# A change to a kernel

A Trainium2 kernel in Tile for eight cores. Each change is traced through the code before it is run; then its result is given, and at the end why.

## The inputs

From the reference program:

~~~python
kernel_name = 'mk_sandwich_d1_jaxref_r8_aa481d'
_drawn_inputs = setup_float32
def setup_float32(seed: int=0):
    np.random.seed(seed)
    _w = jnp.asarray
    def _L0_attn_setup():
        import jax, jax.numpy as jnp
        import numpy as np
        B, N, C = (2, 256, 128)
        H = 16
        D = C // H
        key = jax.random.key(0)
        ks = jax.random.split(key, 5)
        s = 0.02
        return {'x': jax.random.normal(ks[0], (B, N, C), dtype=jnp.float32), 'qkv_w': jax.random.normal(ks[1], (C, 3 * C), dtype=jnp.float32) * s, 'qkv_b': jax.random.normal(ks[2], (3 * C,), dtype=jnp.float32) * s, 'proj_w': jax.random.normal(ks[3], (C, C), dtype=jnp.float32) * s, 'proj_b': jax.random.normal(ks[4], (C,), dtype=jnp.float32) * s}
    _L0_attn_in = _L0_attn_setup()
    def _L0_ffn_setup():
        import jax, jax.numpy as jnp
        import numpy as np
        D_IN, D_HID = (128, 512)
        def _ternary(key, shape):
            return jax.random.randint(key, shape, -1, 2).astype(jnp.float32)
        def _tlin(x, w, s):
            return jnp.einsum('bsi,oi->bso', x, w) * s
        key = jax.random.key(0)
        ks = jax.random.split(key, 12)
        inv = lambda fan: 1.0 / np.sqrt(fan).astype(np.float32)
        return {'x': jax.random.normal(ks[0], (4, 256, D_IN), dtype=jnp.float32), 'w1_w': _ternary(ks[1], (D_HID, D_IN)), 'w1_s': jax.random.uniform(ks[2], (D_HID,), dtype=jnp.float32) * inv(D_IN), 'w2_w': _ternary(ks[3], (D_HID, D_IN)), 'w2_s': jax.random.uniform(ks[4], (D_HID,), dtype=jnp.float32) * inv(D_IN), 'h1_w': _ternary(ks[5], (D_HID, D_HID)), 'h1_s': jax.random.uniform(ks[6], (D_HID,), dtype=jnp.float32) * inv(D_HID), 'h2_w': _ternary(ks[7], (D_HID, D_HID)), 'h2_s': jax.random.uniform(ks[8], (D_HID,), dtype=jnp.float32) * inv(D_HID), 'w3_w': _ternary(ks[9], (D_IN, D_HID)), 'w3_s': jax.random.uniform(ks[10], (D_IN,), dtype=jnp.float32) * inv(D_HID)}
    _L0_ffn_in = _L0_ffn_setup()
    _d = {'L0_attn_x': _L0_attn_in['x'], 'L0_attn_qkv_w': _L0_attn_in['qkv_w'], 'L0_attn_qkv_b': _L0_attn_in['qkv_b'], 'L0_attn_proj_w': _L0_attn_in['proj_w'], 'L0_attn_proj_b': _L0_attn_in['proj_b'], 'L0_ffn_w1_w': _L0_ffn_in['w1_w'], 'L0_ffn_w1_s': _L0_ffn_in['w1_s'], 'L0_ffn_w2_w': _L0_ffn_in['w2_w'], 'L0_ffn_w2_s': _L0_ffn_in['w2_s'], 'L0_ffn_h1_w': _L0_ffn_in['h1_w'], 'L0_ffn_h1_s': _L0_ffn_in['h1_s'], 'L0_ffn_h2_w': _L0_ffn_in['h2_w'], 'L0_ffn_h2_s': _L0_ffn_in['h2_s'], 'L0_ffn_w3_w': _L0_ffn_in['w3_w'], 'L0_ffn_w3_s': _L0_ffn_in['w3_s']}
    _x0 = _d['L0_attn_x']
    _d['L0_attn_x'] = jax.random.normal(jax.random.fold_in(jax.random.key(0), 1), (16, 512, 128), dtype=_x0.dtype)
    del _x0
    return _d
def setup_float32(seed=0):
    import zlib
    import numpy as np
    out = dict(_drawn_inputs(seed))
    spreads = {}
    factors = {}
    for name, (base, spread) in spreads.items():
        noise = np.random.default_rng([zlib.crc32(name.encode()), seed]).standard_normal(out[name].shape)
        drawn = base * np.exp(spread * noise) if base else spread * noise
        out[name] = jnp.asarray(drawn.astype(out[name].dtype))
    for name, factor in factors.items():
        out[name] = (out[name] * factor).astype(out[name].dtype)
    return out
def setup_inputs():
    return {k: jnp.asarray(v).astype(jnp.bfloat16) for k, v in setup_float32(0).items()}
~~~

## The kernel

This version passes the check below. Parts that the changes do not touch are left out, as marked.

~~~python
import numpy as np
import concourse.bass as bass
import concourse.tile as tile
from concourse import mybir
from concourse.libnrt import PhysicalAddress
from concourse.replica_groups import get_cc_xor_peer_info
from concourse.libnrt import get_dma_mask_from_physical, logical_to_physical_core_id
from concourse.masks import make_identity
F32 = mybir.dt.float32
BF = mybir.dt.bfloat16
I32 = mybir.dt.int32
AF = mybir.ActivationFunctionType
OP = mybir.AluOpType
ET = mybir.EngineType
AX = mybir.AxisListType
P = 128
C = 128
H = 16
D = 8
EPS = 1e-5
SCALE = float(D) ** -0.5
# ... lines 22 to 28 stand in the diff
        self.deps = [d for d in deps if d is not None]
        self.frees = list(frees)
# ... lines 31 to 37 stand in the diff
    def add(self, *a, **k):
        op = Op(*a, **k)
        op.id = len(self.ops)
        self.ops.append(op)
        return op
# ... lines 43 to 49 stand in the diff
        banks = [()] * n
        wait = [len(o.deps) for o in self.ops]
        users = [[] for _ in range(n)]
        for o in self.ops:
            for d in o.deps:
                users[d.id].append(o)
        pending = {}
        def admit(o):
            e = o.eng[0]
# ... lines 59 to 65 stand in the diff
                admit(o)
        order = []
        while pending:
            tail = self.last is not None and end[self.last.id] is not None
            cand = {}
            got = {}
            for r, o in pending.values():
                start = r
                for e in o.eng:
                    if free[e] > start:
                        start = free[e]
                if o.need:
                    if o.need not in got:
                        got[o.need] = self.pick(o.need, avail, tail)
                    bk = got[o.need]
# ... lines 81 to 88 stand in the diff
                first = min(c)[0]
                x = min((y for y in c if y[0] <= first + 120), key=lambda y: (y[1], y[0], y[2]))
                limit = x[0] + (x[3].dur + x[3].cols * 0.7) * 0.6
                soon = [y for y in c if y[1] < x[1] - 5 and y[0] < limit]
                if soon:
# ... lines 94 to 98 left out
            start, _, k, o = pick
            del pending[k]
            if o.need:
                banks[k] = got[o.need]
                for b in banks[k]:
                    avail[b] = None
            dur = o.dur
            e = o.eng[0]
            if o.table and o.table != table:
                table = o.table
# ... lines 109 to 122 stand in the diff
                if not wait[u.id]:
                    admit(u)
        if len(order) < n:
            return None
        return end, order, banks
    def run(self, t0, prio=None):
        end, order, banks = self.plan(t0, prio or [o.prio for o in self.ops])
        for o in order:
            o.banks = banks[o.id]
        for o in order:
            o.fn(*([o.banks] if o.need else []))
    @staticmethod
    def pick(need, avail, tail):
        if need == "pair2":
            ks = sorted((k for k in range(3) if avail[2 * k] is not None and avail[2 * k + 1] is not None),
                        key=lambda k: max(avail[2 * k], avail[2 * k + 1]))
# ... lines 139 to 141 left out
        kind, n = need
        pool = (6, 7) if kind == "m" and not tail else range(8)
        bs = sorted((b for b in pool if avail[b] is not None), key=lambda b: avail[b])
        if kind == "m" and tail and len(bs) < 4:
# ... lines 146 to 149 left out
def kernel(tc, ins, outs):
    nc = tc.nc
    x_in = ins["L0_attn_x"]
    out = outs[0]
    import contextlib
    es = contextlib.ExitStack()
    with es:
# ... lines 157 to 163 stand in the diff
        solo = [psum.tile([P, 512], F32, name=f"solo{k}", offset=2048 * k) for k in range(8)]
        def bank(b, shape=None, dt=F32):
            v = early[b - 8][:] if b >= 8 else solo[b][:]
            if dt == BF:
                v = v.bitcast(BF)
# ... lines 169 to 174 left out
            return v[:, 0:size].rearrange(f"p ({' '.join(names)}) -> p {' '.join(names)}", **dict(zip(names[1:], shape[1:])))
        es.enter_context(tc.manual_schedule(engines={ET.Activation, ET.PE, ET.DVE, ET.Pool}))
        x_sb = [cst.tile([P, 2, 2, C], BF, name=f"x{b}") for b in range(2)]
        wqkv = cst.tile([P, 384], BF, name="wqkv")
        brow0 = cst.tile([1, 384], BF, name="brow0")
        bvB = cst.tile([P, 128], BF, name="bvB")
        pbB = cst.tile([P, 128], BF, name="pbB")
        projw = cst.tile([P, 128], BF, name="projw")
# ... lines 183 to 185 left out
        nc.sync.dma_start(out=brow0[:], in_=qkvb[:].unsqueeze(0))
        nc.sync.dma_start(out=x_sb[1][:], in_=x_in[1, :, :].rearrange("(u p t) c -> p u t c", u=2, t=2))
        nc.sync.dma_start(out=bvB[:], in_=qkvb[256:384].unsqueeze(0).broadcast_to([P, 128]))
        nc.sync.dma_start(out=pbB[:], in_=ins["L0_attn_proj_b"][:].unsqueeze(0).broadcast_to([P, 128]))
        wnat = {}
        snat = {}
        for nm, o, i in (("w1", 512, 128), ("w2", 512, 128), ("h1", 512, 512), ("h2", 512, 512), ("w3", 128, 512)):
            oc = o // P
            wnat[nm] = cst.tile([P, oc, i], BF, name=f"wn_{nm}")
            snat[nm] = cst.tile([P, oc], BF, name=f"sn_{nm}")
            nc.sync.dma_start(out=wnat[nm][:], in_=ins[f"L0_ffn_{nm}_w"][:, :].rearrange("(p oc) i -> p oc i", oc=oc))
            nc.sync.dma_start(out=snat[nm][:], in_=ins[f"L0_ffn_{nm}_s"][:].rearrange("(p oc) -> p oc", oc=oc))
            if nm == "w2":
                nc.sync.dma_start(out=projw[:], in_=ins["L0_attn_proj_w"][:, :])
        ident = cst.tile([P, P], BF, name="ident")
# ... lines 201 to 206 stand in the diff
        nc.vector.memset(one_row[:], 1.0)
        epsc = cst.tile([P, 1], F32, name="epsc")
        nc.vector.memset(epsc[:], EPS)
        warm = cst.tile([1, 1], F32, name="warm")
        nc.scalar.activation(warm[:], one1[:], AF.Sqrt)
        onec = cst.tile([P, 1], BF, name="onec")
        nc.vector.memset(onec[:], 1.0)
        wqk = cst.tile([P, 2, 4, P], BF, name="wqk")
        nc.vector.memset(wqk[:], 0.0)
        brow = cst.tile([1, 2, 4, P], BF, name="brow")
        nc.vector.memset(brow[:], 0.0)
        nc.vector.memset(brow[:, 1, :, :].rearrange("p j (i e) -> p (j i) e", i=4)[:, :, D:D + 1], 1.0)
        negmax = [cst.tile([P, 4, 512], BF, name=f"negmax{b}") for b in range(2)]
        vaug = [cst.tile([P, 4, H, 32], BF, name=f"vaug{b}") for b in range(2)]
        nc.gpsimd.memset(negmax[0][:].rearrange("p j q -> p (j q)").bitcast(F32), 0.0)
        serial = [0]
        class Norm:
            def __init__(self, n):
                serial[0] += 1
                k = serial[0]
                self.n = n
                self.st = cst.tile([P, n, 6], F32, name=f"st{k}")
                self.mv = cst.tile([P, n, 2], F32, name=f"mv{k}")
                self.ve = cst.tile([P, n, 1], F32, name=f"ve{k}")
                self.r = cst.tile([P, n, 1], F32, name=f"rs{k}")
            def stats(self, srcs):
                for k, v in enumerate(srcs):
                    nc.vector.bn_stats(self.st[:, k, :], v)
                for k in range(self.n):
                    nc.vector.bn_aggr(self.mv[:, k, :], self.st[:, k, :])
            def rstd(self):
                nc.gpsimd.tensor_scalar(self.ve[:], self.mv[:, :, 1:2], EPS, None, op0=OP.add)
                nc.gpsimd.tensor_tensor(self.r[:], self.ve[:], nhalf[:, 0:self.n].unsqueeze(2), op=OP.pow)
# ... lines 240 to 247 left out
        xn = [cst.tile([P, 4, C], BF, name=f"xn{b}") for b in range(2)]
        norm0 = [(Norm(2), Norm(2)), Norm(4)]
        def ln_stats(b):
            norm0[b].stats([x_sb[b][:, u, t, :] for u in range(2) for t in range(2)])
        def ln_apply(b):
            for k in range(4):
                nc.vector.tensor_scalar(xn[b][:, k, :], x_sb[b][:, k // 2, k % 2, :], norm0[b].mean(k), norm0[b].rs(k), op0=OP.subtract, op1=OP.mult)
        def ln0_apply(h, ts=(0, 1)):
            for t in ts:
                nc.vector.tensor_scalar(xn[0][:, 2 * h + t, :], x_sb[0][:, h, t, :], norm0[0][h].mean(t), norm0[0][h].rs(t), op0=OP.subtract, op1=OP.mult)
        for h in range(2):
            norm0[0][h].stats([x_sb[0][:, h, t, :] for t in range(2)])
        wsq = cst.tile([P, 256], BF, name="wsq")
        nc.scalar.activation(wsq[:], wqkv[:, 0:256], AF.Square)
        bsq = cst.tile([1, 256], BF, name="bsq")
# ... lines 263 to 275 left out
        fill_wqk(1)
        norm0[0][1].root()
        nc.scalar.activation(warm[:], one1[:], AF.Exp)
        fill_brow(0)
# ... lines 280 to 285 stand in the diff
        hn = cst.tile([1, 32], F32, name="hn")
        norm0[0][0].invert()
        ln0_apply(0)
        nc.vector.tensor_reduce(hn[:], cps.rearrange("p (g e) -> p g e", e=D), axis=AX.X, op=OP.add)
        norm0[0][1].invert()
        hp = cst.tile([1, 16], F32, name="hp")
        nc.vector.tensor_tensor(hp[:], hn[:, 0:16], hn[:, 16:32], op=OP.mult)
        hm = cst.tile([1, 1], F32, name="hm")
        flag = cst.tile([1, 1], I32, name="flag")
        limit = (SAFE / (129.0 * SCALE)) ** 2
        bcol = cst.tile([P, 10], F32, name="bcol")
        bps = bank(7)[:, 0:10]
        qT = [[cst.tile([P, 512], BF, name=f"qT{b}{j}") for j in range(4)] for b in range(2)]
        kT = [[cst.tile([P, 512], BF, name=f"kT{b}{j}") for j in range(4)] for b in range(2)]
        xnTs = [cst.tile([P, 512], BF, name=f"xnT{b}") for b in range(2)]
        ALL = slice(0, 512)
        def turn_x(b, bk, ks=range(4)):
            tp = bank(bk, dt=BF)
            for k in ks:
                nc.tensor.transpose(tp[:, k * P:(k + 1) * P], xn[b][:, k, :], ident[:])
        def turn_x_evac(b, bk, sl=ALL):
            nc.vector.tensor_copy(xnTs[b][:, sl], bank(bk, dt=BF)[:, sl])
        def qk_mm(b, j, which, bk, sl=ALL):
            nc.tensor.matmul(bank(bk)[:, sl], lhsT=wqk[:, which, j, :], rhs=xnTs[b][:, sl], start=True, stop=True)
        def qk_evac(b, j, which, bk, act=False, slow=False, sl=ALL):
            bias = bcol[:, which * 4 + j:which * 4 + j + 1]
            dst = (qT, kT)[which][b][j]
            if act:
                nc.scalar.activation(dst[:, sl], bank(bk)[:, sl], AF.Identity, bias=bias)
            elif which == 0 and not slow:
                nc.vector.scalar_tensor_tensor(dst[:, sl], bank(bk)[:, sl], bias, negmax[b][:, j, sl], op0=OP.add, op1=OP.add)
            else:
                nc.vector.tensor_scalar(dst[:, sl], bank(bk)[:, sl], bias, None, op0=OP.add)
        dense = [cst.tile([P, 512], BF, name=f"dense{w}") for w in range(2)]
        def dense_mm(w, bk):
            nc.tensor.matmul(bank(bk), lhsT=wqkv[:, w * 128:(w + 1) * 128], rhs=xnTs[1][:], start=True, stop=True)
        def dense_evac(w, bk):
            nc.vector.tensor_scalar(dense[w][:], bank(bk), bcol[:, 8 + w:9 + w], None, op0=OP.add)
# ... lines 324 to 328 left out
        def blank(w):
            for j in range(4):
                nc.gpsimd.memset((qT, kT)[w][1][j][:].bitcast(F32), ones_pair if w else 0.0)
        def v_mm(b, bk):
            for k in range(4):
                nc.tensor.matmul(bank(bk)[:, k * P:(k + 1) * P], lhsT=xnTs[b][:, k * P:(k + 1) * P], rhs=wqkv[:, 256:384], start=True, stop=True)
        def v_evac(b, bk):
            nc.vector.tensor_tensor(
                vaug[b][:, :, :, 0:D], bank(bk, (4, H, D)),
# ... lines 338 to 367 left out
        for nm in wnat:
# ... lines 369 to 371 left out
        def scale_weight(nm, a, lo, hi):
            ws, sf = wS[nm]
            if a == 0 and lo == 0:
                nc.gpsimd.tensor_scalar(sf[:], snat[nm][:], 0.5 if nm == "w2" else 1.0, None, op0=OP.mult)
            nc.gpsimd.tensor_scalar(ws[:, a, lo:hi], wnat[nm][:, a, lo:hi], sf[:, a:a + 1], None, op0=OP.mult)
        def turn_weight(nm, g, bk):
            ws = wS[nm][0]
            oc, i = ws.shape[1], ws.shape[2]
            ic = i // P
            for n, (k, a) in enumerate([(k, a) for k in range(ic) for a in range(oc)][g * 8:g * 8 + 8]):
                src = ws[:, a, :].rearrange("p (m c) -> p c m", c=ic)[:, k, :] if ic > 1 else ws[:, a, :]
                nc.tensor.transpose(bank(bk, (8, P), BF)[:, n, :], src, ident[:])
# ... lines 384 to 387 left out
        NU = len(UNITS)
        nq = [P * len(ts) for _, _, ts in UNITS]
# ... lines 390 to 397 left out
        def scores(g, bks):
            u, j, ks = groups[g]
            b, qh, ts = UNITS[u]
            q0 = qh * 256 + ts[0] * P
            n = nq[u]
            for x, kt in enumerate(ks):
                for i in range(4):
                    nc.tensor.matmul(pair[bks[i] // 2][:, bks[i] % 2, :].rearrange("p (k q) -> p k q", q=n)[:, x, :], lhsT=kT[b][j][32 * i:32 * i + 32, kt * P:(kt + 1) * P],
                                     rhs=qT[b][j][32 * i:32 * i + 32, q0:q0 + n],
                                     start=True, stop=True, tile_position=(32 * i, 0))
        def expo(g, c, bks):
            u, j, ks = groups[g]
            pt = ptp.tile([P, 2, len(ks), nq[u]], BF, name="pt")
            nc.scalar.activation(pt[:].rearrange("p h k q -> p h (k q)"), pair[bks[2 * c] // 2][:], AF.Exp, scale=SCALE)
            pts[g, c] = pt
        def units(nm, shape, dt=BF):
            return [cst.tile([P] + shape(len(UNITS[u][2])), dt, name=f"{nm}{u}") for u in range(NU)]
        o_sb = units("o_sb", lambda n: [n, H, D])
        oT = units("oT", lambda n: [n * P])
        oU = units("oU", lambda n: [4, n * P])
        pa = units("pa", lambda n: [n, C], F32)
        x1 = units("x1", lambda n: [n, C], F32)
        xn2 = units("xn2", lambda n: [n, C])
        xn2T = units("xn2T", lambda n: [n * P])
# ... lines 422 to 427 left out
        gT = units("gT", lambda n: [4, n * P])
        hp1 = units("hp1", lambda n: [4, n * P])
        h1 = units("h1", lambda n: [4, n * P])
# ... lines 431 to 433 left out
        def nt(u):
            return range(len(UNITS[u][2]))
        def av(u, j, gs, bk):
# ... lines 437 to 447 left out
        def av_evac(u, j, bk):
            n = len(nt(u))
            po = bank(bk, (n, 4, D + 1))
            rc = rec[u][:, :, 4 * j:4 * j + 4, :]
            nc.vector.reciprocal(rc, po[:, :, :, D:D + 1])
            nc.vector.tensor_tensor(o_sb[u][:, :, 4 * j:4 * j + 4, :], po[:, :, :, 0:D], rc.broadcast_to([P, n, 4, D]), op=OP.mult)
        def avt(u, j, gs, bk):
            b = UNITS[u][0]
            for g in gs:
                for x, kt in enumerate(groups[g][2]):
                    for i in range(4):
                        nc.tensor.matmul(bank(bk)[32 * i:32 * i + 32, 0:nq[u]], lhsT=vaug[b][:, kt, 4 * j + i, :], rhs=pts[g, i // 2][:, i % 2, x, :],
                                         start=(kt == 0), stop=(kt == 3), skip_group_check=True, tile_position=(0, 32 * i))
        def avt_evac(u, j, bk):
            nc.vector.tensor_copy(oU[u][:, j, :], bank(bk)[:, 0:nq[u]])
        def turn_o(u, bk):
            tp = bank(bk, (len(nt(u)), 4, P), BF)
            for t in nt(u):
                for j in range(4):
                    nc.tensor.transpose(tp[:, t, j, :], oU[u][:, j, t * P:(t + 1) * P], ident[:])
        def turn_o_evac(u, bk):
            n = len(nt(u))
            tp = bank(bk, (n, H, 32), BF)
            nc.vector.reciprocal(rec[u][:], tp[:, :, :, D:D + 1])
            nc.vector.tensor_tensor(o_sb[u][:], tp[:, :, :, 0:D], rec[u][:].broadcast_to([P, n, H, D]), op=OP.mult)
# ... lines 473 to 475 left out
        def proj_bias(u, bk):
            for t in nt(u):
                nc.tensor.matmul(bank(bk)[:, t * P:(t + 1) * P], lhsT=one_row[:], rhs=pbB[0:1, :], start=(t == 0), stop=False, skip_group_check=True)
        def proj(u, bk, direct):
            for t in nt(u):
                nc.tensor.matmul(bank(bk)[:, t * P:(t + 1) * P], lhsT=oT[u][:, t * P:(t + 1) * P], rhs=projw[:], start=not direct, stop=True, skip_group_check=direct)
# ... lines 482 to 488 left out
        def nshift(u, nm):
            nc.gpsimd.tensor_tensor(mr[u][:], nm.mv[:, :, 0:1], nm.r[:], op=OP.mult)
            nc.gpsimd.tensor_scalar(mr[u][:], mr[u][:], -1.0, None, op0=OP.mult)
        def out_shift(u, nm):
            nm.rstd()
            nc.gpsimd.tensor_tensor(nm.ve[:], nm.mv[:, :, 0:1], nm.r[:], op=OP.mult)
            nc.gpsimd.tensor_tensor(nm.ve[:], mr[u][:], nm.ve[:], op=OP.subtract)
        def out_scale(u, nm, bk):
            for t in nt(u):
                nc.scalar.activation(y[u][:, t, :], bank(bk)[:, t * P:(t + 1) * P], AF.Identity, bias=nm.ve[:, t, :], scale=nm.rs(t))
        def out_add(u):
            nc.gpsimd.tensor_tensor(yo[u][:], y[u][:], x1[u][:], op=OP.add)
# ... lines 501 to 503 left out
        def turn2(u, src, bk):
            for t in nt(u):
                nc.tensor.transpose(bank(bk, dt=BF)[:, t * P:(t + 1) * P], src(t), ident[:])
        def turn2_evac(u, dst, bk):
            nc.vector.tensor_copy(dst[:], bank(bk, dt=BF)[:, 0:nq[u]])
# ... lines 509 to 511 left out
        def layer_in(w, u, h, bk):
            for o in range(2):
                nc.tensor.matmul(half(u, bk)[:, o, :], lhsT=wT[w][:, 0, 2 * h + o, :], rhs=xn2T[u][:], start=True, stop=True)
        def layer_h(w, src, u, h, os_, is_, bk):
            for o in os_:
                for i in is_:
                    nc.tensor.matmul(half(u, bk)[:, o, :], lhsT=wT[w][:, i, 2 * h + o, :], rhs=src[u][:, i, :],
                                     start=(i == 0 and o == 0), stop=(i == 3), skip_group_check=True)
        def out_mm(u, bk):
            for t in nt(u):
                for i in range(4):
                    nc.tensor.matmul(bank(bk)[:, t * P:(t + 1) * P], lhsT=h2[u][:, i, t * P:(t + 1) * P], rhs=wT["w3"][:, i, 0, :], start=(i == 0), stop=(i == 3))
        def out_center(u, nm, bk):
            for t in nt(u):
                nc.vector.tensor_scalar(y[u][:, t, :], bank(bk)[:, t * P:(t + 1) * P], nm.mean(t), None, op0=OP.subtract)
        def out_final(u, nm):
            for t in nt(u):
                nc.vector.scalar_tensor_tensor(yo[u][:, t, :], y[u][:, t, :], nm.rs(t), x1[u][:, t, :], op0=OP.mult, op1=OP.add)
        slots = []
        for u in range(NU):
            if UNITS[u][:2] not in slots:
                slots.append(UNITS[u][:2])
        gath = [cst.tile([P, 8, 2, C], BF, name=f"gath{s}") for s in range(len(slots))]
        def part(u, r):
# ... lines 536 to 539 left out
        def open_cc():
            cch.append(es.enter_context(tc.collective(replica_groups=[list(range(8))], shared_outs=[g[:] for g in gath], sems=NU)))
        def send(us_):
            cc = cch[0]
            for arm in tc.SwitchCoreId([ET.Pool, ET.SP], n=128):
# ... lines 545 to 547 left out
                if rank == 0:
# ... lines 549 to 552 left out
                    for s, (b, qh) in enumerate(slots):
# ... lines 554 to 557 left out
                        for u in mine:
                            nc.gpsimd.tensor_copy(part(u, 0), yo[u][:])
# ... lines 560 to 562 left out
                else:
                    mask = get_dma_mask_from_physical(arm.pa.phys, rp.phys)
                    for u in us_:
                        cc.remote_dma(part(u, rank), yo[u][:], remote_sem=cc.sems[u], pid=rp.pnc, routing_id=rp.rid, dma_engine_mask=mask)
        LO, HI = slice(0, 256), slice(256, 512)
        for s in range(2):
            for j in range(4):
# ... lines 570 to 576 stand in the diff
        nc.vector.tensor_scalar(flag[:], hm[:], limit, None, op0=OP.is_gt)
        qk_mm(0, 0, 0, 9, LO)
        qk_mm(0, 0, 1, 8, LO)
        qk_evac(0, 0, 1, 8, act=True, sl=LO)
# ... lines 581 to 586 stand in the diff
        pl = Planner()
        n = len(groups)
        def evac(src, dur, fn, prio, eng="DVE", deps=(), which=None):
            k = 0 if which is None else which
            return pl.add(eng, dur, lambda: fn(src.banks[k]), [src] + list(deps), prio, frees=[(src, which)])
# ... lines 592 to 609 stand in the diff
        for j in (2, 3):
            for w in range(2):
                plan_qk(0, j, w, [tx0], 0.4 + j)
        st1 = pl.add("DVE", 1150, lambda: ln_stats(1), [tx0], 8)
        pw1 = pl.add("POOL", 1300, norm0[1].rstd, [st1], 0)
        ap1 = pl.add("DVE", 900, lambda: ln_apply(1), [pw1], 4.5)
        def aug1():
# ... lines 617 to 633 stand in the diff
        for j in range(4):
            ready[1, j] = [settle]
        scaled = {}
        wready = {}
        def plan_weight(nm, prio, step):
            i = wnat[nm].shape[2]
# ... lines 640 to 651 stand in the diff
        plan_weight("h1", 13, 256)
        plan_weight("h2", 15.2, 256)
        plan_weight("w3", 15.3, 256)
        pl.add("POOL", 1500, open_cc, (), 12.6)
# ... lines 656 to 680 stand in the diff
        def plan_unit(u):
            late = u == z
            kind = "late" if late else "m"
            q = (2 if late else 8) + 0.1 * u
# ... lines 685 to 742 stand in the diff
                    e = pl.add("ACT", 50 + 214 * k, lambda h=h, sl=sl: nc.scalar.activation(dst[u][:, sl, :], half(u, a[h].banks[0]), AF.Gelu), [m, a[h]], pr)
                    e.table = "gelu"
                    e.frees = [(a[h], None)]
                    outs_.append(e)
                return outs_
            if u < z - 2:
                es_ = []
                for h, sl in enumerate(HALF):
# ... lines 751 to 757 stand in the diff
                    e.frees = [(a, None)]
                    es_.append(e)
                ge = pl.add("ACT", 95 + 427 * k, lambda: nc.scalar.activation(h1[u][:], hp1[u][:], AF.Gelu), es_ + [last], 15 + u)
                ge.table = "gelu"
                hs = [ge, ge]
            else:
# ... lines 764 to 781 stand in the diff
~~~

## The check

Each version is built for the chip and then run in the instruction-level simulator with its race detector on. The run must end, and the outputs must be finite and agree with the reference within bounds. A version can fail by a data race, a semaphore race, a deadlock, NaN or inf, wrong values, a read of memory that it has not written, or a refusal by the build. The simulator fills memory that was never written with NaN and refuses most reads of bytes that still belong to an earlier tile. Tile gives a tile its slot at its first write; tiles of one tag take their slots in the order in which the code first writes them, while other ready work may be reordered; a deadlock over slots is found when the kernel is built.

## Change 1, to the kernel above

~~~diff
--- before.py
+++ after.py
@@ -22,7 +22,8 @@
 SAFE = 70.0
 UNITS = ((0, 0, (0, 1)), (0, 1, (0, 1)), (1, 0, (0, 1)), (1, 1, (0,)), (1, 1, (1,)))
 class Op:
-    def __init__(self, eng, dur, fn, deps=(), prio=50, cols=0, need=None, frees=()):
+    def __init__(self, eng, dur, fn, deps=(), prio=50, cols=0, need=None, frees=(), mode=0):
+        self.mode = mode
         self.eng = eng if isinstance(eng, tuple) else (eng,)
         self.dur, self.fn, self.prio, self.need = dur, fn, prio, need
         self.cols, self.weight = cols if isinstance(cols, tuple) else (cols, cols)
@@ -31,7 +32,14 @@
         self.banks = ()
         self.table = None
 class Planner:
-    HOP = {"ACT": 230, "DVE": 130, "PE": 130, "POOL": 200, "SP": 200}
+    HOP = {
+        "ACT": {"PE": 197, "DVE": 155, "POOL": 80, "SP": 200, "ACT": 0},
+        "DVE": {"PE": 197, "ACT": 142, "POOL": 70, "SP": 200, "DVE": 60},
+        "PE": {"DVE": 149, "ACT": 190, "POOL": 80, "SP": 200, "PE": 0},
+        "POOL": {"PE": 197, "DVE": 155, "ACT": 180, "SP": 200, "POOL": 0},
+        "SP": {"PE": 200, "DVE": 200, "ACT": 200, "POOL": 200, "SP": 0},
+    }
+    TICKS = {3: 3500, 4: 2500}
     def __init__(self):
         self.ops = []
         self.last = None
@@ -43,7 +51,8 @@
     def plan(self, t0, prio):
         free = dict(t0)
         avail = [t0["PE"]] * 8
-        ticks = {}
+        ticks = dict(self.TICKS)
+        mode = 0
         table = "exp"
         n = len(self.ops)
         end = [None] * n
@@ -59,7 +68,7 @@
             hop = self.HOP[e]
             r = 0
             for d in o.deps:
-                r = max(r, end[d.id] + (hop if d.eng != o.eng else 60 if e == "DVE" else 0))
+                r = max(r, end[d.id] + hop[d.eng[0]])
             pending[o.id] = (r, o)
         for o in self.ops:
             if not wait[o.id]:
@@ -81,8 +90,8 @@
                     if bk is None:
                         continue
                     for b in bk:
-                        if avail[b] + 130 > start:
-                            start = avail[b] + 130
+                        if avail[b] > start:
+                            start = avail[b]
                 cand.setdefault(o.eng[0], []).append((start, prio[o.id], o.id, o))
             pick = None
             for c in cand.values():
@@ -109,14 +118,21 @@
                 dur += 1283
             if e == "PE":
                 t = int(start // 3413)
-                dur += o.cols * (0.513 if ticks.get(t - 1, 0) >= 3060 else 0.833)
-                ticks[t] = ticks.get(t, 0) + o.weight
+                if o.mode != mode:
+                    mode = o.mode
+                    if start - free["PE"] < 108:
+                        dur += 108 - (start - free["PE"])
+                dur += o.cols * ((0.513 if ticks.get(t - 2, 0) >= 3060 else 0.417) if ticks.get(t - 1, 0) >= 3060 else 0.833)
+                for q in range(t, int((start + dur) // 3413) + 1):
+                    part = min(start + dur, (q + 1) * 3413.0) - max(start, q * 3413.0)
+                    if part > 0:
+                        ticks[q] = ticks.get(q, 0) + o.weight * part / dur
             end[k] = start + dur
             for x in o.eng:
                 free[x] = end[k]
             for f, which in o.frees:
                 for b in ([banks[f.id][which]] if which is not None else banks[f.id]):
-                    avail[b] = end[k]
+                    avail[b] = end[k] + self.HOP["PE"][e]
             order.append(o)
             for u in users[k]:
                 wait[u.id] -= 1
@@ -157,7 +173,7 @@
         cst = es.enter_context(tc.sbuf_pool(name="cst", bufs=1))
         wk = es.enter_context(tc.sbuf_pool(name="wk", bufs=3))
         sm = es.enter_context(tc.sbuf_pool(name="sm", bufs=6))
-        ptp = es.enter_context(tc.sbuf_pool(name="ptp", bufs=8))
+        ptp = es.enter_context(tc.sbuf_pool(name="ptp", bufs=10))
         psum = es.enter_context(tc.psum_pool(name="psum", bufs=1))
         pair = [psum.tile([P, 2, 512], F32, name=f"pair{k}", offset=4096 * k) for k in range(3)]
         early = [psum.tile([P, 512], F32, name=f"early{k}", offset=8192 + 2048 * k) for k in range(2)]
@@ -201,6 +217,11 @@
         make_identity(nc, ident[:])
         nhalf = cst.tile([P, 4], F32, name="nhalf")
         nc.gpsimd.memset(nhalf[:], -0.5)
+        rest = cst.tile([P, P], BF, name="rest")
+        nc.vector.memset(rest[:], 0.0)
+        def spin(n):
+            for _ in range(n):
+                nc.tensor.matmul(pair[0][:, 0, 0:P], lhsT=rest[:], rhs=rest[:], start=True, stop=True)
         one1 = cst.tile([1, 1], BF, name="one1")
         nc.vector.memset(one1[:], 1.0)
         one_row = cst.tile([1, P], BF, name="one_row")
@@ -280,6 +301,7 @@
         fill_brow(1)
         nc.gpsimd.memset(vaug[0][:].rearrange("p k h e -> p (k h e)").bitcast(F32), 0.0)
         nc.gpsimd.memset(vaug[0][:, :, :, D:D + 1], 1.0)
+        spin(25)
         cps = bank(8)[0:1, 0:256]
         nc.tensor.matmul(cps, lhsT=onec[:], rhs=wsq[:], start=True, stop=False)
         nc.tensor.matmul(cps, lhsT=one1[:], rhs=bsq[:], start=False, stop=True)
@@ -570,7 +592,9 @@
                 nc.tensor.matmul(bps[:, s * 4 + j:s * 4 + j + 1], lhsT=brow[:, s, j, :], rhs=one1[:], start=True, stop=True)
         for w in range(2):
             nc.tensor.matmul(bps[:, 8 + w:9 + w], lhsT=brow0[:, w * 128:(w + 1) * 128], rhs=one1[:], start=True, stop=True)
+        spin(2)
         turn_x(0, 6, (0, 1))
+        spin(5)
         turn_x_evac(0, 6, LO)
         nc.vector.reduce_max(hm[:], hp[:], axis=AX.X)
         nc.vector.tensor_copy(bcol[:], bps)
@@ -581,6 +605,7 @@
         ln0_apply(1, (0,))
         qk_evac(0, 0, 0, 9, sl=LO)
         ln0_apply(1, (1,))
+        spin(7)
         unsafe = nc.values_load(flag[0:1, 0:1], engines=[ET.PE, ET.DVE], min_val=0, max_val=1)
         turn_x(0, 6, (2,))
         row_max(0)
@@ -592,18 +617,18 @@
         ready = {}
         vready = {}
         def plan_qk(b, j, w, dep, prio):
-            m = pl.add("PE", 20, lambda bks: qk_mm(b, j, w, bks[0]), dep, prio, cols=512, need=("m", 1))
+            m = pl.add("PE", 0, lambda bks: qk_mm(b, j, w, bks[0]), dep, prio, cols=512, need=("m", 1))
             ready.setdefault((b, j), []).append(evac(m, 660, lambda bk: qk_evac(b, j, w, bk), prio))
         def plan_v(b, dep, prio):
-            m = pl.add("PE", 20, lambda bks: v_mm(b, bks[0]), dep, prio, cols=512, need=("m", 1))
+            m = pl.add("PE", 0, lambda bks: v_mm(b, bks[0]), dep, prio, cols=512, need=("m", 1))
             vready[b] = evac(m, 602, lambda bk: v_evac(b, bk), prio)
         ready[0, 0] = []
         tx0 = pl.add("PE", 0, lambda bks: turn_x(0, bks[0], (3,)), (), 0.02, cols=128, need=("m", 1))
         tx0 = evac(tx0, 200, lambda bk: turn_x_evac(0, bk, HI), 0)
         half0 = {}
         for w in (1, 0):
-            m = pl.add("PE", 20, lambda bks, w=w: qk_mm(0, 0, w, bks[0], HI), [tx0], 0.05 + 3 * (1 - w), cols=256, need=("m", 1))
-            half0[w] = evac(m, 330, lambda bk, w=w: qk_evac(0, 0, w, bk, sl=HI), 0.05 + 3 * (1 - w))
+            m = pl.add("PE", 0, lambda bks, w=w: qk_mm(0, 0, w, bks[0], HI), [tx0], 0.05 + 3 * (1 - w), cols=256, need=("m", 1))
+            half0[w] = evac(m, 396, lambda bk, w=w: qk_evac(0, 0, w, bk, sl=HI), 0.05 + 3 * (1 - w))
         plan_qk(0, 1, 0, [tx0], 0.1)
         plan_qk(0, 1, 1, [tx0], 0.2)
         plan_v(0, [tx0], 0.3)
@@ -617,17 +642,17 @@
             nc.gpsimd.memset(vaug[1][:].rearrange("p k h e -> p (k h e)").bitcast(F32), 0.0)
             nc.gpsimd.memset(vaug[1][:, :, :, D:D + 1], 1.0)
         va1 = pl.add("POOL", 1300, aug1, (), 1.2)
-        nm1 = [pl.add("POOL", 1300, lambda w=w: blank(w), (), 1 + 0.1 * w) for w in range(2)]
+        nm1 = [pl.add("POOL", 964, lambda w=w: blank(w), (), 1 + 0.1 * w) for w in range(2)]
         def arm1(bks):
             row_max(1)
         rm1 = pl.add(("PE", "DVE"), 700, arm1, [ap1] + nm1, 5, need=("m", 2))
         rm1.frees = [(rm1, None)]
-        tx1 = pl.add("PE", 20, lambda bks: turn_x(1, bks[0]), [rm1], 5, cols=512, need=("m", 1))
+        tx1 = pl.add("PE", 0, lambda bks: turn_x(1, bks[0]), [rm1], 5, cols=512, need=("m", 1))
         tx1e = evac(tx1, 331, lambda bk: turn_x_evac(1, bk), 5)
         plan_v(1, [tx1e, va1], 6.9)
         dn = []
         for w in range(2):
-            m = pl.add("PE", 20, lambda bks, w=w: dense_mm(w, bks[0]), [tx1e], 6 + w, cols=512, need=("m", 1))
+            m = pl.add("PE", 0, lambda bks, w=w: dense_mm(w, bks[0]), [tx1e], 6 + w, cols=512, need=("m", 1))
             dn.append(evac(m, 660, lambda bk, w=w: dense_evac(w, bk), 6 + w))
         sp = [pl.add("SP", 1600, lambda j=j, w=w: spread(j, w), [dn[w]], j) for j in range(4) for w in range(2)]
         settle = pl.add("SP", 2500, lambda: None, sp, 10)
@@ -640,12 +665,12 @@
             ops = []
             for a in range(wnat[nm].shape[1]):
                 for lo in range(0, i, step):
-                    ops.append(pl.add("POOL", 60 + 4 * step, lambda a=a, lo=lo: scale_weight(nm, a, lo, lo + step), (), prio))
+                    ops.append(pl.add("POOL", 254 + 2.5 * step + (0 if a or lo else 283), lambda a=a, lo=lo: scale_weight(nm, a, lo, lo + step), ops[:1], prio))
             wready[nm] = []
             count = wnat[nm].shape[1] * i // P
             for g in range((count + 7) // 8):
                 n = min(8, count)
-                t = pl.add("PE", 20, lambda bks, g=g: turn_weight(nm, g, bks[0]), ops, prio, cols=128 * n, need=("m", 1))
+                t = pl.add("PE", 0, lambda bks, g=g: turn_weight(nm, g, bks[0]), ops, prio, cols=128 * n, need=("m", 1))
                 wready[nm].append(evac(t, 62 + 67 * n, lambda bk, g=g: turn_weight_evac(nm, g, bk), prio))
         plan_weight("w1", 11, 128)
         plan_weight("w2", 12, 128)
@@ -656,25 +681,28 @@
         S = {}
         E = {}
         A = {}
+        V = {}
         for g in range(n):
             u, j, ks = groups[g]
             b = UNITS[u][0]
-            S[g] = pl.add("PE", 220, lambda bks, g=g: scores(g, bks), ready[b, j] + [S.get(g - 1)] + ([half0[1]] if j == 0 and b == 0 and g else []) + ([half0[0]] if j == 0 and b == 0 and u else []), 0, cols=(512, 512), need="pair2")
+            S[g] = pl.add("PE", 0, lambda bks, g=g: scores(g, bks), ready[b, j] + [S.get(g - 1)] + ([half0[1]] if j == 0 and b == 0 and g else []) + ([half0[0]] if j == 0 and b == 0 and u else []), 0, cols=(512, 512), need="pair2", mode=1)
             E[g] = []
             for c in range(2):
                 prev = E[g][0] if c else (E[g - 1][1] if g else None)
-                e = pl.add("ACT", 904, lambda g=g, c=c: expo(g, c, S[g].banks), [S[g], prev], 1)
+                e = pl.add("ACT", 904, lambda g=g, c=c: expo(g, c, S[g].banks), [S[g], prev, V.get(g - 5)], 1)
                 e.frees = [(S[g], 2 * c), (S[g], 2 * c + 1)]
                 E[g].append(e)
             if g + 1 == n or groups[g + 1][:2] != (u, j):
                 gs = [k for k in range(n) if groups[k][:2] == (u, j)]
                 ready_ = [E[k][c] for k in gs for c in range(2)] + [vready[b]]
                 if u == z:
-                    m = pl.add("PE", 100 + 27 * 8 * nq[u] // P, lambda bks, u=u, j=j, gs=gs: av(u, j, gs, bks[0]), ready_, 1, cols=(0, 144 * nq[u] // P), need=("m", 1))
+                    m = V[g] = pl.add("PE", 390, lambda bks, u=u, j=j, gs=gs: av(u, j, gs, bks[0]), ready_, 1, cols=(0, 144 * nq[u] // P), need=("m", 1))
                     A[u, j] = evac(m, 330, lambda bk, u=u, j=j: av_evac(u, j, bk), 1)
                 else:
-                    m = pl.add("PE", 220, lambda bks, u=u, j=j, gs=gs: avt(u, j, gs, bks[0]), ready_, 1, cols=4 * nq[u], need=("m", 1))
+                    m = V[g] = pl.add("PE", 0, lambda bks, u=u, j=j, gs=gs: avt(u, j, gs, bks[0]), ready_, 1, cols=4 * nq[u], need=("m", 1), mode=2)
                     A[u, j] = evac(m, 65 + 134 * nq[u] // P, lambda bk, u=u, j=j: avt_evac(u, j, bk), 1)
+                for k in gs:
+                    V[k] = m
         last = E[n - 1][1]
         pl.last = last
         done = {}
@@ -685,58 +713,58 @@
             k = len(nt(u))
             ready_ = [A[u, j] for j in range(4)]
             if not late:
-                t = pl.add("PE", 30, lambda bks: turn_o(u, bks[0]), ready_, q, cols=512 * k, need=(kind, 1))
-                ready_ = [evac(t, 260 + 170 * k, lambda bk: turn_o_evac(u, bk), q)]
-            t = pl.add("PE", 30, lambda bks: turn2(u, lambda t: o_sb[u][:, t, :, :].rearrange("p h e -> p (h e)"), bks[0]), ready_, q, cols=128 * k, need=(kind, 1))
-            t = evac(t, 200, lambda bk: turn2_evac(u, oT[u], bk), q)
+                t = pl.add("PE", 0, lambda bks: turn_o(u, bks[0]), ready_, q, cols=512 * k, need=(kind, 1))
+                ready_ = [evac(t, 261 + 233 * k, lambda bk: turn_o_evac(u, bk), q)]
+            t = pl.add("PE", 0, lambda bks: turn2(u, lambda t: o_sb[u][:, t, :, :].rearrange("p h e -> p (h e)"), bks[0]), ready_, q, cols=128 * k, need=(kind, 1))
+            t = evac(t, 65 + 67 * k, lambda bk: turn2_evac(u, oT[u], bk), q)
             if late:
-                p0 = pl.add("PE", 30, lambda bks: proj_bias(u, bks[0]), [A[u, 0], last], 2.5, cols=128 * k, need=(kind, 1))
-                p = pl.add("PE", 30, lambda: proj(u, p0.banks[0], True), [t, p0], q, cols=128 * k)
+                p0 = pl.add("PE", 0, lambda bks: proj_bias(u, bks[0]), [A[u, 0], last], 2.5, cols=128 * k, need=(kind, 1))
+                p = pl.add("PE", 0, lambda: proj(u, p0.banks[0], True), [t, p0], q, cols=128 * k)
             else:
-                p = pl.add("PE", 30, lambda bks: proj(u, bks[0], False), [t], q, cols=128 * k, need=(kind, 1))
+                p = pl.add("PE", 0, lambda bks: proj(u, bks[0], False), [t], q, cols=128 * k, need=(kind, 1))
             na, nb, ny = Norm(k), Norm(k), Norm(k)
             if late:
-                st = pl.add("DVE", 300 * k, lambda: na.stats([bank(p0.banks[0])[:, t * P:(t + 1) * P] for t in nt(u)]), [p], q)
+                st = pl.add("DVE", 202 + 200 * k, lambda: na.stats([bank(p0.banks[0])[:, t * P:(t + 1) * P] for t in nt(u)]), [p], q)
             else:
-                c = evac(p, 335, lambda bk: nc.vector.tensor_tensor(pa[u][:], bank(bk, (k, C)), pbB[:].unsqueeze(1).broadcast_to([P, k, C]), op=OP.add), q)
-                st = pl.add("DVE", 300 * k, lambda: na.stats([pa[u][:, t, :] for t in nt(u)]), [c], q)
+                c = evac(p, 69 + 133 * k, lambda bk: nc.vector.tensor_tensor(pa[u][:], bank(bk, (k, C)), pbB[:].unsqueeze(1).broadcast_to([P, k, C]), op=OP.add), q)
+                st = pl.add("DVE", 269 + 202 * k, lambda: na.stats([pa[u][:, t, :] for t in nt(u)]), [c], q)
             w = pl.add("POOL", 780 if k == 1 else 960, na.rstd, [st], 0)
             if late:
                 x = evac(p0, 260 * k, lambda bk: resid(u, na, lambda t: bank(bk)[:, t * P:(t + 1) * P]), q, deps=[w, p])
             else:
                 x = pl.add("DVE", 260 * k, lambda: resid(u, na, lambda t: pa[u][:, t, :]), [w], q)
-            st = pl.add("DVE", 360 * k, lambda: nb.stats([x1[u][:, t, :] for t in nt(u)]), [x], q)
+            st = pl.add("DVE", 202 + 200 * k, lambda: nb.stats([x1[u][:, t, :] for t in nt(u)]), [x], q)
             wa = w
             w = pl.add("POOL", 780 if k == 1 else 960, nb.rstd, [st], 0)
             ap = pl.add("DVE", 260 * k, lambda: apply2(u, nb), [w], q)
             if late:
                 rc = pl.add("DVE", 400 * k, lambda: recenter(u, na), [ap], 22)
             else:
-                rc = pl.add("POOL", 500, lambda: nshift(u, na), [wa], 22)
-            t = pl.add("PE", 30, lambda bks: turn2(u, lambda t: xn2[u][:, t, :], bks[0]), [ap], q, cols=128 * k, need=(kind, 1))
-            xt = evac(t, 200, lambda bk: turn2_evac(u, xn2T[u], bk), q)
+                rc = pl.add("POOL", 427, lambda: nshift(u, na), [wa], 22)
+            t = pl.add("PE", 0, lambda bks: turn2(u, lambda t: xn2[u][:, t, :], bks[0]), [ap], q, cols=128 * k, need=(kind, 1))
+            xt = evac(t, 65 + 67 * k, lambda bk: turn2_evac(u, xn2T[u], bk), q)
             q = (3 if late else 16 + u if u < z - 1 else 14)
             half_us = []
             if late:
                 for h, sl in enumerate(HALF):
-                    m = pl.add("PE", 20, lambda bks, h=h: layer_in("w1", u, h, bks[0]), [xt] + wready["w1"], q, cols=256 * k, need=("late", 1))
+                    m = pl.add("PE", 0, lambda bks, h=h: layer_in("w1", u, h, bks[0]), [xt] + wready["w1"], q, cols=256 * k, need=("late", 1))
                     tt = pl.add("ACT", 50 + 214 * k, lambda m=m, sl=sl: nc.scalar.activation(th[u][:, sl, :], half(u, m.banks[0]), AF.Tanh, scale=0.5), [m], 0)
                     half_us.append(evac(m, 65 + 268 * k, lambda bk, sl=sl: nc.vector.scalar_tensor_tensor(
                         us[u][:, sl, :], th[u][:, sl, :], 1.0, half(u, bk), op0=OP.add, op1=OP.mult), q, deps=[tt]))
             else:
                 es_ = []
                 for h, sl in enumerate(HALF):
-                    m = pl.add("PE", 20, lambda bks, h=h: layer_in("w1", u, h, bks[0]), [xt] + wready["w1"], q - 0.5, cols=256 * k, need=("m", 1))
+                    m = pl.add("PE", 0, lambda bks, h=h: layer_in("w1", u, h, bks[0]), [xt] + wready["w1"], q - 0.5, cols=256 * k, need=("m", 1))
                     es_.append(evac(m, 65 + 268 * k, lambda bk, sl=sl: nc.vector.tensor_copy(a_sb[u][:, sl, :], half(u, bk)), q - 0.5))
                 tt = pl.add("ACT", 95 + 427 * k, lambda: nc.scalar.activation(th[u][:], a_sb[u][:], AF.Tanh, scale=0.5), es_, 0)
                 gt = pl.add("DVE", 65 + 535 * k, lambda: nc.vector.scalar_tensor_tensor(us[u][:], th[u][:], 1.0, a_sb[u][:], op0=OP.add, op1=OP.mult), [tt], q)
                 half_us = [gt, gt]
             gs = []
             for h, sl in enumerate(HALF):
-                m = pl.add("PE", 20, lambda bks, h=h: layer_in("w2", u, h, bks[0]), ([xt] if late else half_us) + wready["w2"], q, cols=256 * k, need=(kind, 1))
+                m = pl.add("PE", 0, lambda bks, h=h: layer_in("w2", u, h, bks[0]), ([xt] if late else half_us) + wready["w2"], q, cols=256 * k, need=(kind, 1))
                 gs.append(evac(m, 65 + 268 * k, lambda bk, sl=sl: nc.vector.tensor_tensor(gT[u][:, sl, :], half(u, bk), us[u][:, sl, :], op=OP.mult), q, deps=[half_us[h]]))
             def direct(w, src, dst, sdeps, pr):
-                a = [pl.add("PE", 20, lambda bks, h=h: layer_h(w, src, u, h, range(2), range(2), bks[0]), [sdeps[0], last] + wready[w], pr + 0.01 * h, cols=512 * k, need=("late", 1)) for h in range(2)]
+                a = [pl.add("PE", 0, lambda bks, h=h: layer_h(w, src, u, h, range(2), range(2), bks[0]), [sdeps[0], last] + wready[w], pr + 0.01 * h, cols=512 * k, need=("late", 1)) for h in range(2)]
                 outs_ = []
                 for h, sl in enumerate(HALF):
                     m = pl.add("PE", 0, lambda h=h: layer_h(w, src, u, h, range(2), range(2, 4), a[h].banks[0]), [a[h]] + sdeps, pr - 0.02 + 0.01 * h, cols=512 * k)
@@ -751,7 +779,7 @@
                     m = None
                     for o in range(2):
                         if o == 0:
-                            m = a = pl.add("PE", 20, lambda bks, h=h: layer_h("h1", gT, u, h, [0], range(4), bks[0]), gs + wready["h1"], q + 1.5, cols=512 * k, need=("m", 1))
+                            m = a = pl.add("PE", 0, lambda bks, h=h: layer_h("h1", gT, u, h, [0], range(4), bks[0]), gs + wready["h1"], q + 1.5, cols=512 * k, need=("m", 1))
                         else:
                             m = pl.add("PE", 0, lambda h=h, a=a: layer_h("h1", gT, u, h, [1], range(4), a.banks[0]), [a], q + 1.4, cols=512 * k)
                     e = pl.add("DVE", 65 + 268 * k, lambda a=a, sl=sl: nc.vector.tensor_copy(hp1[u][:, sl, :], half(u, a.banks[0])), [a, m], q)
@@ -764,18 +792,18 @@
                 hs = direct("h1", gT, h1, gs, 4 if late else 15.5 + u)
             h2s = direct("h2", h1, h2, hs, 5 if late else 15 + u)
             pr = 6 if late else 14.5 + u
-            m = pl.add("PE", 20, lambda bks: out_mm(u, bks[0]), h2s + wready["w3"], pr, cols=512 * k, need=("late", 1))
-            st = pl.add("DVE", 300 * k, lambda: ny.stats([bank(m.banks[0])[:, t * P:(t + 1) * P] for t in nt(u)]), [m], pr)
+            m = pl.add("PE", 0, lambda bks: out_mm(u, bks[0]), h2s + wready["w3"], pr, cols=512 * k, need=("late", 1))
+            st = pl.add("DVE", 202 + 200 * k, lambda: ny.stats([bank(m.banks[0])[:, t * P:(t + 1) * P] for t in nt(u)]), [m], pr)
             if not late:
-                w = pl.add("POOL", (960 if k > 1 else 780) + 500, lambda: out_shift(u, ny), [st, rc], 0)
-                c = evac(m, 170 * k, lambda bk: out_scale(u, ny, bk), pr, eng="ACT", deps=[w])
-                return pl.add("POOL", 80 + 130 * k, lambda: out_add(u), [c, x], pr)
+                w = pl.add("POOL", 1434 if k > 1 else 1269, lambda: out_shift(u, ny), [st, rc], 0)
+                c = evac(m, 344 * k, lambda bk: out_scale(u, ny, bk), pr, eng="ACT", deps=[w])
+                return pl.add("POOL", 139 + 270 * k, lambda: out_add(u), [c, x], pr)
             w = pl.add("POOL", 780, ny.rstd, [st], 0)
-            c = evac(m, 300 * k, lambda bk: out_center(u, ny, bk), pr, deps=[st])
+            c = evac(m, 260 * k, lambda bk: out_center(u, ny, bk), pr, deps=[st])
             f = pl.add("DVE", 260 * k, lambda: out_final(u, ny), [c, w, rc], pr)
             return f
         fin = [plan_unit(u) for u in range(NU)]
         half_n = NU // 2
         pl.add("POOL", 2200, lambda: send(range(half_n)), fin[:half_n], 60)
         pl.add("POOL", 2200, lambda: send(range(half_n, NU)), fin, 60)
-        pl.run({"PE": 15250, "ACT": 15000, "DVE": 15100, "POOL": 13200, "SP": 13200})
+        pl.run({"PE": 14900, "ACT": 14800, "DVE": 14945, "POOL": 17941, "SP": 13200})
~~~

### Trace

1. The diff, in order.
 - `Op` gains `mode`. `HOP` becomes a nested table, and `TICKS` seeds `ticks`.
 - `plan` changes its hop lookup, bank availability and PE cost model.
 - `ptp` goes from 8 to 10 slots of tag `pt`.
 - `rest` [128,128] bf16 and `spin(n)` are new. `spin` writes `pair[0][:, 0, 0:P]`, which is PSUM bank 0, and is called with 25, 2, 5 and 7.
 - Durations change in all the `pl.add` calls.
 - `scale_weight` ops gain `ops[:1]` as a dependency.
 - `V` is new: `expo` of group g depends on `V.get(g - 5)`.
 - The start times given to `pl.run` change.

2. Planner lookups. `r = max(r, end[d.id] + hop[d.eng[0]])` needs a row for each engine and a key for each producer. Every row (ACT, DVE, PE, POOL, SP) holds all five keys. `rm1` has the tuple engine `("PE","DVE")`; its first entry, "PE", is a valid key on both sides. `avail[b] = end[k] + self.HOP["PE"][e]` uses the `e` set by `e = o.eng[0]` a few lines above, and nothing in the printed lines between rebinds it. Lines 94 to 98 are left out and may not be judged.

3. Can the PE model divide by zero? The division `o.weight * part / dur` runs only when `part > 0`, and `part` is at most `dur`, so a zero `dur` skips it. The late `av` op has `cols=(0, ...)` and `dur` 390. `dict(self.TICKS)` copies, so repeated plans do not share state. These numbers choose the issue order only; data dependencies are still traced by the framework from the emitted instructions.

4. Does any producer get emitted after its consumer because times moved? An op is admitted only when `wait[u.id]` reaches zero, so the explicit dependencies bind the emission order whatever the costs are. Pairs relying on priority alone need a look.
 - `scale_weight` writes `sf` only at `a == 0 and lo == 0`. Later pieces read `sf`. With `ops[:1]`, the first piece has an empty dependency list and each other piece waits for it. That order was by priority and id, and is now bound.
 - `open_cc` (priority 12.6, no dependencies) must come before `send`, which reads `cch[0]`. Both are POOL ops. While `open_cc` is pending its start is no later than that of `send`, so it stays within the 120 window and its lower priority beats 60; `soon` only moves towards lower priorities. The order holds.
 - The two `send` ops: the second depends on all of `fin`, a superset of the first's, and at equal start the smaller id wins. First precedes second.

5. The `pt` ring, by hand. Units 0 to 2 have n = 256; one bank pair entry of 512 columns gives `len(ks)` = 2, so two groups per j and 8 groups a unit. Units 3 and 4 have n = 128, `len(ks)` = 4, one group per j, 4 each. Total 24 + 8 = 32 groups, 64 tiles of 2·512·2 = 2048 bytes. With 10 slots, tile (g, c) reuses the slot of (g−5, c), as the `prev` chain makes the order c = 0, 1 within g and then g + 1.
 - g = 0 to 4: `V.get` gives None, which `self.deps` filters out; slots 0 to 9 are free.
 - g = 5: `V.get(0)`. `V[1]` was set at g = 1, and `for k in gs` set `V[0]` and `V[1]`. So `expo(5)` is emitted after the `avt` of groups 0 and 1, the last reader of slot 0's tile.
 - g = 24: `V.get(19)` belongs to pair (18, 19), set. g = 31: `V.get(26)`, a single group, set.
 In every case g−5's partner is at most g−4, hence already built.

6. Does the new edge close a cycle in the planner? `V[g-5]` waits on the exponentials of groups up to g−4, on `vready` and on one "m" bank. Those exponentials precede E[g] and need nothing from it. Before `tail`, "m" means banks 6 and 7. Their holders are freed by DVE evacuations, among them `qk_evac`, `v_evac`, `turn_weight_evac`, `avt_evac`, `turn_o_evac` and the `a_sb` copies. For non-late units the w2 matmul waits for `half_us` before it takes a bank, so no "m" bank is held across an ACT op that stands behind E[g]. `rm1` takes both banks but frees them itself. `direct`, which does hold banks across ACT, depends on `last`. So `V` can always proceed, and the slot wait on ACT points at PE work already issued ahead.

7. `spin` operands. `rest` is written by `nc.vector.memset(rest[:], 0.0)` over all 128×128 before the first `spin(25)`, so no NaN is read. lhsT and rhs are bf16 in SBUF, K = M = N = 128; output is 512 bytes in one bank, fp32, `start=True, stop=True`. Legal for TensorE.

8. Can `spin` damage an accumulation? The PSUM page of the Trainium skill states that a first matmul clears the written bits of the whole 2 KiB bank over the quadrants it writes. The bank is 0.
 - `spin(25)` stands before the `cps` group, which lies in bank 8, i.e. `early[0]` at byte 8192, physical bank 4.
 - `spin(2)` follows the `bps` matmuls in bank 7; `turn_x` uses bank 6. `qk_mm(0,0,…)` uses 9 and 8, physical banks 5 and 4. `spin(7)` comes before `row_max(0)`, whose banks are left out.
 No open group sits in bank 0 among the printed lines.

9. Does a later reader see the spin's zeros, or collide? `scores` writes all of its regions with `start=True` before `expo` reads them. PE writes to bank 0 follow in PE order; the TensorE page states that matmuls complete in program order. No other engine reads the spin output. Tile's tracking orders any other engine's access to the bank.

10. Space. Growth is 2·2048 + 256 = 4352 bytes per partition, small; the full sum cannot be formed since several `units` lines and the `wk` tiles are left out. A rough sum of the visible tiles stays under the usable 208 KiB, not with great room.

11. Remaining edits: out-stage durations and `nshift` change numbers only. `out_shift` still waits on `[st, rc]`, `out_final` on `[c, w, rc]`.

12. Weighing. The riskiest new access is the reuse of a `pt` slot at g = 5, closed by `V.get(g - 5)` matching exactly ten slots. `spin` is closed by the memset and the disjoint banks. What remains is the space total and the unseen lines. The forecast is that it passes.

Verdict before the run: it passes the check (chance of passing: 84 in 100).

### Result

The version passed the check.

## Why change 1 passed

A near version deadlocked:

~~~text
concourse.bass_interp.DeadlockException: Deadlock detected!
Tile pair0_109 (needed by I-678, InstMatmult from kernel.py::427) is waiting for a slot of tag 'offset=0 bytes=4096 bufs=1 align_bytes=32' of pool 'psum' (bufs=1); live tiles on the bytes of that tag's free slots: solo0_114.
If tiles on the same bytes must be live at the same time, give one of them other bytes, for example with offset= or a larger ring window.
Core 0, ins I-679, InstMatmult from kernel.py::427 deadlocked waiting for instruction I-678, InstMatmult from kernel.py::427 to start in instruction I-679
[cut]
~~~

From that version to this one:

~~~diff
--- before.py
+++ after.py
@@ -222,5 +222,5 @@
         def spin(n):
             for _ in range(n):
-                nc.tensor.matmul(bank(0)[:, 0:P], lhsT=rest[:], rhs=rest[:], start=True, stop=True)
+                nc.tensor.matmul(pair[0][:, 0, 0:P], lhsT=rest[:], rhs=rest[:], start=True, stop=True)
         one1 = cst.tile([1, 1], BF, name="one1")
         nc.vector.memset(one1[:], 1.0)
~~~

`spin` most easily breaks the lifetimes of PSUM tiles. `pair[0]` has `offset=4096 * k` with k = 0, bytes 0 to 4095; `solo[0]` sits at byte 0 with 2048 bytes. The two share bank 0. Tile gives a tile its slot at its first write and keeps it until its last access.

The line that keeps the order is `nc.tensor.matmul(pair[0][:, 0, 0:P], ...)`. The early writes belong to `pair[0]`, which `scores` and `expo` use next. In the printed lines `solo[0]` is first written only in the tail: before it, `pool = (6, 7) if kind == "m" and not tail else range(8)` keeps "m" work off bank 0, and "late" work depends, directly or through its inputs, on `last`, the final exponential.

The near version wrote `bank(0)[:, 0:P]`, which is `solo[0]`. That tile then took its bytes at the first `spin` and stayed live until its tail uses, which need the exponentials, which need `scores` to write `pair[0]`. The message says this: `pair0_109` waits for a slot and the live tile is `solo0_114`. I-678 comes from line 427, which is the matmul of `scores`: line 405 of the kernel, moved down by the 22 lines that the diff adds above it. The rule comes from the message and Tile's slot rule, not from a skill page.

On a chip. No chip run of this version is shown, and a pass in the simulator leaves that open.

The trace in hindsight. The forecast was right, but no step asked which tile owns bank 0 in time. Steps 8 and 9 tested written bits, readers and collisions, not the overlap of `pair[0]` with `solo[0]`. Step 12 is false in "closed by the memset and the disjoint banks": `spin` writes bank 0, the bytes of `solo[0]` and the bank that `scores` uses; the tile name is what closes it. Step 5 recounts: 24 + 8 = 32 groups, 64 tiles of 2048 bytes, ten slots against g − 5; the `groups` lines are left out and their form was inferred. Step 10 recounts: 4096 + 256 = 4352 bytes; its "rough sum" was a guess, settled by the build. The banks of `row_max(0)`, left out in step 8, stay unknown; the pass shows only that they made no fault in this run. Step 1 is false in "Durations change in all the `pl.add` calls": several keep theirs, such as `expo` at 904, `open_cc` at 1500 and both `send` ops at 2200. Step 3 is false in "the issue order only": through `avail` and `tail` the numbers also choose the PSUM banks that `pick` returns.

To carry over. When a filler matmul is added on a PSUM bank that several tile names overlay, check which name it writes: a tile first written early and used again late holds those bytes against an overlaying tile needed in between.
